# A change to a kernel

A Trainium2 kernel in raw Bass. Each change is traced through the code before it is run; then its result is given, and at the end why.

## The inputs

From the reference program:

~~~python
kernel_name = 'mk_gps_d2_gnn_r32_a1f4c3'
~~~

The reference program's inputs, by name, type and shape:

~~~text
x: float32 [3125, 256]
src: int32 [53125]
dst: int32 [53125]
L0_gnn_eps_down: float32 []
L0_gnn_W1_down: float32 [256, 64]
L0_gnn_lng_down: float32 [64]
L0_gnn_lnb_down: float32 [64]
L0_gnn_W2_down: float32 [64, 256]
L0_gnn_eps_up: float32 []
L0_gnn_W1_up: float32 [256, 64]
L0_gnn_lng_up: float32 [64]
L0_gnn_lnb_up: float32 [64]
L0_gnn_W2_up: float32 [64, 256]
L0_gnn_ln1_g: float32 [256]
L0_gnn_ln1_b: float32 [256]
L0_gnn_ln2_g: float32 [256]
L0_gnn_ln2_b: float32 [256]
L0_gnn_dir_emb: float32 [2, 256]
L0_mix_Wqkv: float32 [768, 256]
L0_mix_ln1_g: float32 [256]
L0_mix_ln1_b: float32 [256]
L0_mix_W1: float32 [256, 256]
L0_mix_b1: float32 [256]
L0_mix_W2: float32 [256, 256]
L0_mix_b2: float32 [256]
L0_mix_ln2_g: float32 [256]
L0_mix_ln2_b: float32 [256]
L0_ffn_gamma: float32 [256]
L0_ffn_beta: float32 [256]
L0_ffn_Wr: float32 [256, 8]
L0_ffn_br: float32 [8]
L0_ffn_W1: float32 [8, 256, 512]
L0_ffn_b1: float32 [8, 512]
L0_ffn_W2: float32 [8, 512, 256]
L0_ffn_b2: float32 [8, 256]
L1_gnn_W1: float32 [256, 256]
L1_gnn_b1: float32 [256]
L1_gnn_W2: float32 [256, 256]
L1_gnn_att_src: float32 [256]
L1_gnn_att_dst: float32 [256]
L1_gnn_b2: float32 [256]
L1_mix_Wq: float32 [256, 256]
L1_mix_Wkv: float32 [512, 256]
L1_mix_Wproj: float32 [256, 256]
L1_mix_bproj: float32 [256]
L1_ffn_gate_w: float32 [256, 16]
L1_ffn_gate_b: float32 [16]
L1_ffn_w1: float32 [16, 256, 512]
L1_ffn_w2: float32 [16, 256, 512]
L1_ffn_w3: float32 [16, 512, 256]
~~~

## The kernel

This version passes the check below. Parts that the changes do not touch are left out, as marked.

~~~python
from contextlib import ExitStack
import concourse.bass as bass
from concourse import mybir
F32 = mybir.dt.float32
F32R = mybir.dt.float32r
BF16 = mybir.dt.bfloat16
F16 = mybir.dt.float16
I32 = mybir.dt.int32
ALU = mybir.AluOpType
ACT = mybir.ActivationFunctionType
AX = mybir.AxisListType
NODES = 3125
EDGES = 53125
C = 256
KC = C // 128
ROWS = 125
TILES = NODES // ROWS
GROUP = 5
GROUPS = TILES // GROUP
GROWS = GROUP * ROWS
HEADS = 8
HD = C // HEADS
HPB = 128 // HD
KVW = 128 + HPB
WIN = 25
WINS = NODES // WIN
WPT = ROWS // WIN
# ... lines 28 to 34 stand in the diff
START = 4
ZERO = range(120, 152)
BANKS = (range(152, 200), range(200, 248))
FRONT_SEMS, ADJ_SEMS, MIX_SEMS, UP_SEMS, ROUTE_SEMS, EXPERTS_SEMS, TAIL1_SEMS, GCN_SEMS, PROJECT_SEMS, GAT_SEMS, SETTLE_SEMS = 25, 30, 48, 16, 26, 30, 14, 10, 15, 16, 48
LN_EPS = 1e-5
PAIRS = ((0, 2), (2, 4), (4, 5))
SPLIT = ((0, 500), (500, 625))
def rows_dma(eng, out, in_, sem):
    eng.dma_start(out[0:DMA_ROWS], in_[0:DMA_ROWS]).then_inc(sem, 16)
    eng.dma_start(out[DMA_ROWS:ROWS], in_[DMA_ROWS:ROWS]).then_inc(sem, 16)
class Banks:
    def __init__(self, nc):
        self.stage, self.armed = 0, 0
        self.zero = [nc.alloc_semaphore(f"from_zero{n}", num=n) for n in ZERO]
        nc.gpsimd.sem_clear(ZERO)
        self.sems = [[nc.alloc_semaphore(f"signal{n}", num=n) for n in bank] for bank in BANKS]
        for bank in BANKS:
            nc.gpsimd.sem_clear(bank)
        self.arm(nc.gpsimd, 2)
        nc.all_engine_barrier()
    def arm(self, eng, count):
        self.armed = count
        eng.sem_clear(BANKS[self.stage % 2])
        for sem in self.sems[self.stage % 2][:count]:
            eng.sem_inc(sem, START)
class Memory:
    def __init__(self, nc, stack, stage, banks):
        self.nc, self.stack, self.stage = nc, stack, stage
        self.unused, self.signals = list(banks.sems[banks.stage % 2][:banks.armed]), {}
        banks.stage += 1
    def sb(self, name, shape, dt=F32):
        return self.stack.enter_context(self.nc.sbuf_tensor(f"{self.stage}_{name}", list(shape), dt))
# ... lines 67 to 84 left out
def layer_norm_affine(dve, nc, src, out, mv, std, rstd, std_ready, value, gain, shift):
    for u in range(GROUP):
        nc.vector.scalar_tensor_tensor(out(u), src(u), mv[:, u, 0:1], gain, ALU.subtract, ALU.mult)
# ... lines 88 to 93 left out
def split3(dve, nc, whole, rest, parts):
    nc.vector.tensor_copy(parts[0], whole)
    dve.drain()
    nc.vector.tensor_tensor(rest, whole, parts[0], ALU.subtract)
# ... lines 98 to 100 left out
    return nc.vector.tensor_tensor(parts[2], rest, parts[1], ALU.subtract)
def split2(dve, nc, whole, parts):
    nc.vector.tensor_copy(parts[0], whole)
    dve.drain()
    return nc.vector.tensor_tensor(parts[1], whole, parts[0], ALU.subtract)
# ... lines 106 to 111 left out
def copy_transposed(nc, dst, banks, fn=ACT.Copy, bias=None):
    for k in range(KC):
        more = {} if bias is None else {"bias": bias[:, k:k + 1]}
        nc.scalar.activation(dst[:, k, 0:4 * ROWS], banks[k][:, 0:4 * ROWS], fn, **more)
        last = nc.scalar.activation(dst[:, k, 4 * ROWS:GROWS], banks[2][:, k * ROWS:(k + 1) * ROWS], fn, **more)
# ... lines 117 to 142 left out
def constants(nc, K):
    with ExitStack() as st:
# ... lines 145 to 148 left out
        def _(pool):
# ... lines 150 to 160 left out
            nc.gpsimd.iota(K.number_row[:], [[1, 128]], base=0, channel_multiplier=0,
# ... lines 162 to 167 left out
def front(nc, K, stage, w_y, y_width, w_kv, w_q, y_scale, x_from=None, x_landed=None, next_sems=0, edges=None):
    with ExitStack() as st:
# ... lines 170 to 227 left out
        def _(dve):
# ... lines 229 to 248 left out
            def normalise(g, b):
# ... lines 250 to 254 left out
                for u in range(GROUP):
                    last = nc.vector.tensor_scalar(xn[:, u, :], K.X[:, g * GROUP + u, :], mv[:, u, 0:1],
                                                   rstd[:, u:u + 1], ALU.subtract, ALU.mult)
                last.then_inc(xn_ready, 1)
            def group(g, b, then):
                for u in range(GROUP):
# ... lines 261 to 265 left out
                    else:
                        nc.vector.tensor_scalar(K.Y[:, t, 0:y_width], y, y_scale[:, bass.ds(t, 1)], None,
# ... lines 268 to 273 left out
                    if edges is not None:
# ... lines 275 to 278 left out
                        if (g, u) == (1, 3):
                            edges.keys(dve)
# ... lines 281 to 289 left out
                tiles = bass.ds(g * GROUP, GROUP)
# ... lines 291 to 297 left out
                for h in range(KC):
                    last = nc.vector.scalar_tensor_tensor(K.QT[:, h, bass.ds(g * GROWS, GROWS)],
# ... lines 300 to 316 left out
        def _(pool):
            K.banks.arm(pool, next_sems)
            def save(g):
                pool.wait_ge(xn_ready, g + 1 + START)
                nc.gpsimd.tensor_copy(K.XN[:, bass.ds(g * GROUP, GROUP), :], xn[:]).then_inc(xn_saved, 1)
            def add(g, b):
                tiles = bass.ds(g * GROUP, GROUP)
# ... lines 324 to 413 left out
class MixDown:
    def __init__(self, nc, stack, D):
        def sb(name, shape):
            return stack.enter_context(nc.sbuf_tensor("md_" + name, list(shape), F32))
# ... lines 418 to 427 left out
    def load(self, sp, sem):
# ... lines 429 to 439 left out
        for n, row in enumerate((D[mix + "ln1_g"], D[mix + "ln2_g"], D[gnn + "ln1_g"], D[gnn + "dir_emb"][0])):
            sp.dma_start(self.wide[:, n, :], row.partition_broadcast(ROWS)).then_inc(sem, 16)
        sp.dma_start(self.flat[:], D[mix + "shift_rows"]).then_inc(sem, 16)
def mix_and_down(nc, K, D):
    W, N = K.md, (TILES + 1) // 2
    WIDE = 2 * ROWS
    with ExitStack() as st:
# ... lines 447 to 456 left out
        row, zr = ([m.sb(f"{n}{i}", (ROWS, 2, C)) for i in range(3)] for n in ("row", "zr"))
# ... lines 458 to 460 left out
        half, crow = m.sb("half", (ROWS, 2)), m.sb("crow", (1, C))
# ... lines 462 to 488 left out
        def _(dve):
# ... lines 490 to 543 left out
            def rows(s):
# ... lines 545 to 549 left out
                v.tensor_tensor(row[s % 3][:, 0:n, :], ps_w[0:ROWS, 0:n * C].rearrange("p (u c) -> p u c", c=C),
                                base[s % 2][:, 0:n, :], ALU.add).then_inc(row_done, 1)
            def relu(s):
                n = tiles(s)[1]
                dve.drain()
                v.tensor_scalar(row[s % 3][:, 0:n, :], row[s % 3][:, 0:n, :], 0.0, None, ALU.max)
            def split(s):
                t, n = tiles(s)
                dve.wait_ge(y_done, s + 1 + START)
                v.tensor_tensor(rest[s % 2][:, 0:n, :], K.Y[:, t:t + n, :], K.Yp[:, t:t + n, 0:64], ALU.subtract)
# ... lines 560 to 562 left out
                v.tensor_tensor(K.Yp[:, t:t + n, 128:192], rest[s % 2][:, 0:n, :], K.Yp[:, t:t + n, 64:128], ALU.subtract)
            dve.drain()
            for s in range(-3, N + 6):
# ... lines 566 to 585 left out
                if live(s):
                    relu(s)
                    moments(s, tiles(s)[1], row[s % 3], ROW)
# ... lines 589 to 595 left out
        def _(act):
# ... lines 597 to 643 left out
            def rows(s):
# ... lines 645 to 647 left out
                normalise(s, zr[s % 3], row[s % 3], ROW, zr_done)
# ... lines 649 to 678 left out
        def _(pool):
            p = nc.gpsimd
            p.memset(half[:], -0.5).then_inc(made, 1)
# ... lines 682 to 684 left out
            def root(s, which):
                n = tiles(s)[1]
                pool.wait_ge(var_ready[which], s + 1 + START)
                p.tensor_tensor(rstd[which][:, s % 4, 0:n], var[which][:, s % 4, 0:n], half[:, 0:n],
# ... lines 689 to 804 left out
                last.then_inc(yy_done, 1)
            pe.wait_ge(made, 2 + START)
            for s in range(-3, N + 6):
                if live(s - 1):
                    up(s - 1)
                if live(s):
                    turn(s, ps_m, z1[s % 2], z1_done, x1t_done, m_done)
                if live(s + 1):
                    rows(s + 1)
                if live(s - 3):
                    turn(s - 3, ps_g, zr[(s - 3) % 3], zr_done, xt_done, g_done)
                if live(s - 4):
                    narrow(s - 4)
                if live(s + 2):
                    attention(s + 2)
                if live(s - 1):
                    out(s - 1)
                if live(s + 2):
                    hidden(s + 2)
class Edges:
    def __init__(self, nc, stack, banks):
        def sb(name, shape, dt=F32):
            return stack.enter_context(nc.sbuf_tensor("edges_" + name, list(shape), dt))
        self.nc = nc
        self.src_i, self.dst_i = sb("src_i", (CH, CHUNKS_PAD), I32), sb("dst_i", (CH, CHUNKS_PAD), I32)
        self.dst_rows_i = sb("dst_rows_i", (128, CHUNK_ROWS), I32)
        self.src_f, self.dst_f = sb("src_f", (CH, CHUNKS_PAD)), sb("dst_f", (CH, CHUNKS_PAD))
        self.dst_rows, self.hi = sb("dst_rows", (128, 4, CH)), sb("hi", (CH, CHUNKS_PAD))
        self.low_all = sb("low", (CH, CHUNKS + FIXED + MORE_MAX))
        self.key_all = sb("key", (CH, CHUNKS + FIXED + MORE_MAX))
# ... lines 835 to 847 stand in the diff
    def load(self, sp, D):
        sp.dma_start(self.src_i[:], D["src_cols"]).then_inc(self.e_in, 16)
        sp.dma_start(self.dst_i[:], D["dst_cols"]).then_inc(self.e_in, 16)
        sp.dma_start(self.dst_rows_i[:], D["dst_rows"]).then_inc(self.e_in, 16)
    def numbers(self):
        p = self.nc.gpsimd
        p.iota(self.key_row[:], [[1, TILES], [TILES, WIN]], base=0, channel_multiplier=0,
               allow_small_or_imprecise_dtypes=True)
        p.iota(self.win_first[:], [[WIN, WINS]], base=0, channel_multiplier=0, allow_small_or_imprecise_dtypes=True)
        p.iota(self.win_key[:], [[WIN * TILES, WINS]], base=0, channel_multiplier=0,
               allow_small_or_imprecise_dtypes=True)
        p.iota(self.win_neg[:], [[-WIN * TILES, WINS + 3]], base=0, channel_multiplier=0,
               allow_small_or_imprecise_dtypes=True)
        p.iota(self.chunk_no[:], [[1, 4]], base=0, channel_multiplier=4,
               allow_small_or_imprecise_dtypes=True).then_inc(self.made, 1)
    def spread_spans(self, pool):
        pool.wait_ge(self.span_ready, 1)
        self.nc.gpsimd.partition_all_reduce(self.span_all[:].rearrange("p a q w -> p (a q w)"),
                                            self.span[:].rearrange("p a q w -> p (a q w)"), 128,
                                            bass.bass_isa.ReduceOp.max).then_inc(self.spread, 1)
    def widen(self, dve):
        v = self.nc.vector
        dve.wait_ge(self.e_in, 48)
        v.tensor_copy(self.src_f[:], self.src_i[:])
        v.tensor_copy(self.dst_f[:], self.dst_i[:])
        v.tensor_copy(self.dst_rows[:].rearrange("p q e -> p (q e)"), self.dst_rows_i[:])
        v.memset(self.low_all[:, CHUNKS_PAD:], -1.0)
        v.memset(self.key_all[:, CHUNKS_PAD:], -1.0)
        dve.wait_ge(self.made, 1)
        v.tensor_scalar(self.rank_up[:], self.chunk_no[:], 1.0, None, ALU.add)
        v.tensor_scalar(self.rank_down[:], self.chunk_no[:], -1.0, float(CHUNK_ROWS), ALU.mult, ALU.add)
        dve.drain()
    def halves(self, dve):
        v = self.nc.vector
        v.tensor_scalar(self.off[:], self.src_f[:], 0.5, 1.0 / ROWS, ALU.add, ALU.mult)
        v.tensor_reduce(self.least[:], self.dst_rows[:], AX.X, ALU.min)
        dve.drain()
        v.tensor_copy(self.hi_i[:], self.off[:])
        v.tensor_reduce(self.most[:], self.dst_rows[:], AX.X, ALU.max)
        dve.drain()
        v.tensor_copy(self.hi[:], self.hi_i[:])
        dve.drain()
    def keys(self, dve):
        v = self.nc.vector
        v.scalar_tensor_tensor(self.off[:], self.hi[:], float(ROWS), self.src_f[:], ALU.mult, ALU.is_gt)
        dve.drain()
        v.tensor_tensor(self.hi[:], self.hi[:], self.off[:], ALU.subtract)
        dve.drain()
        v.scalar_tensor_tensor(self.low, self.hi[:], -float(ROWS), self.src_f[:], ALU.mult, ALU.add)
        v.scalar_tensor_tensor(self.key, self.dst_f[:], float(TILES), self.hi[:], ALU.mult, ALU.add)
    def presence(self, dve):
        v = self.nc.vector
        for q in range(4):
            v.tensor_scalar(self.here[:, q, :], self.win_first[:], float(WIN - 1), self.least[:, q:q + 1],
                            ALU.add, ALU.is_ge)
            v.tensor_scalar(self.here2[:, q, :], self.win_first[:], self.most[:, q:q + 1], None, ALU.is_le)
        dve.drain()
    def spans(self, dve):
        v = self.nc.vector
        v.tensor_tensor(self.here[:], self.here[:], self.here2[:], ALU.mult)
        dve.drain()
        for q in range(4):
            v.tensor_scalar(self.span[:, 0, q, :], self.here[:, q, :], self.rank_up[:, q:q + 1], None, ALU.mult)
            last = v.tensor_scalar(self.span[:, 1, q, :], self.here[:, q, :], self.rank_down[:, q:q + 1], None, ALU.mult)
        last.then_inc(self.span_ready, 1)
    def bounds(self, dve):
        dve.wait_ge(self.spread, 1)
# ... lines 915 to 934 stand in the diff
        E = K.edges
        low_all, key_all, key_row, win_key, table = E.low_all, E.key_all, E.key_row, E.win_key, E.table
        one_s = [m.sb(f"one_s{i}", (CH, FIXED, ROWS), BF16) for i in range(2)]
        one_k = [m.sb(f"one_k{i}", (CH, FIXED, TILES * WIN), BF16) for i in range(2)]
        more_s = [m.sb(f"more_s{i}", (CH, ROWS), BF16) for i in range(2)]
        more_k = [m.sb(f"more_k{i}", (CH, TILES * WIN), BF16) for i in range(2)]
        key_here = [m.sb(f"key_here{w}", (CH, FIXED)) for w in range(WPT)]
        adj = [m.sb(f"tile{i}", (ROWS, TILES, ROWS), BF16) for i in range(2)]
        adj_t = [m.sb(f"tile_t{i}", (ROWS, NODES), BF16) for i in range(2)]
        ps_w = [[m.ps(f"ps_w{i}{j}") for j in range(2)] for i in range(2)]
        ps_t = [m.ps(f"ps_t{i}", (128, 1024), BF16) for i in range(3)]
        ps_d = m.ps("ps_d")
        parts = [m.sb(f"parts{i}", (ROWS, 193)) for i in range(2)]
        two_parts = [m.sb(f"two_parts{i}", (ROWS, 64)) for i in range(2)]
        down_done, parts_ready, half_summed = (
            m.sem(n) for n in ("down_done", "parts_ready", "half_summed"))
        parts_free = m.sem("parts_free")
        turned, turn_used = m.sem("turned"), m.sem("turn_used")
        weights_in = m.sem("weights_in")
        more_ready, more_used = ([m.sem(n + str(i)) for i in range(2)] for n in ("more_ready", "more_used"))
        keyed, one_ready, win_done, win_read, t_done, t_read, stored, t_stored, tile_used = (
            m.sem(n) for n in ("keyed", "one_ready", "win_done", "win_read", "t_done", "t_read",
                               "stored", "t_stored", "tile_used"))
        block = m.block()
        @block.sync
        def _(sp):
            K.md.load(sp, weights_in)
            def store(t, b):
                sp.wait_ge(win_read, t * WPT + WPT + START)
                rows_dma(sp, K.adj[bass.ds(t, 1)].rearrange("t p n -> (t p) n"),
                         adj[b][:].rearrange("p t d -> p (t d)"), stored)
            def store_turned(t, b):
                sp.wait_ge(t_read, t + 1 + START)
                rows_dma(sp, K.adj_t[bass.ds(t, 1)].rearrange("t p n -> (t p) n"), adj_t[b][:], t_stored)
# ... lines 969 to 972 left out
                sp.wait_ge(t_stored, t * 32 + 32 + START)
                sp.nop().then_inc(turn_used, 1)
            def step(t, b):
                store_turned(t - 1, 1 - b)
                landed(t - 1)
                store(t, b)
                turned_landed(t - 1)
            sp.nop().then_inc(tile_used, 2)
            sp.nop().then_inc(turn_used, 2)
            store(0, 0)
            with sp.Fori(0, TILES // 2) as i:
                step(i * 2 + 1, 1)
                step(i * 2 + 2, 0)
            store_turned(TILES - 1, 0)
            landed(TILES - 1)
            turned_landed(TILES - 1)
            sp.wait_ge(weights_in, K.md.LOADS * 16 + START)
        @block.gpsimd
        def _(pool):
            K.banks.arm(pool, MIX_SEMS)
            def sums(t, b, i):
                pool.wait_ge(parts_ready, t + 1 + START)
                pool.wait_ge(parts_free, t + START)
                nc.gpsimd.tensor_tensor(two_parts[b][:], parts[b][:, 0:64], parts[b][:, 64:128],
                                        ALU.add).then_inc(half_summed, 1)
                pool.wait_ge(half_summed, t + 1 + START)
                nc.gpsimd.tensor_tensor(K.AGG[:, t, :], two_parts[b][:], parts[b][:, 128:192], ALU.add)
                nc.gpsimd.tensor_copy(K.DEG[:, bass.ds(t, 1)], parts[b][:, 192:193]).then_inc(parts_free, 1)
            two_by_two(pool, TILES, sums)
# ... lines 1002 to 1014 stand in the diff
                                        key_all[:, bass.ds(first + n + FIXED, 1)], ALU.add,
                                        ALU.is_equal).then_inc(more_ready[half], 1)
                    dve.wait_ge(win_done, win + 1 + START)
                    v.tensor_tensor(one_s[half][:], K.number_row[:, None, 0:ROWS].to_broadcast((CH, FIXED, ROWS)),
                                    low_all[:, bass.ds(first, FIXED)][:, :, None].to_broadcast((CH, FIXED, ROWS)),
                                    ALU.is_equal)
                    dve.wait_ge(keyed, win + 1 + START)
                    for j in range(FIXED):
                        v.tensor_scalar(one_k[half][:, j, :], key_row[:], key_here[w][:, j:j + 1], None,
                                        ALU.is_equal).then_inc(one_ready, 1)
            two_by_two(dve, TILES, tile)
        @block.scalar
        def _(act):
            def keys(t, w):
                win = t * WPT + w
                first = act.value_load(table[:, bass.ds(win, 1)], min_val=0, max_val=CHUNKS)
                nc.scalar.activation(key_here[w][:], key_all[:, bass.ds(first, FIXED)], ACT.Identity,
                                     bias=E.win_neg[:, bass.ds(win, 1)]).then_inc(keyed, 1)
            def window(t, b, w):
                win = t * WPT + w
                act.wait_ge(win_done, win + 3 + START)
                if w == 0:
                    act.wait_ge(tile_used, t + 1 + START)
                for bank, (a, z) in enumerate(((0, 20), (20, 25))):
                    last = nc.scalar.activation(
                        adj[b][:, a:z, w * WIN:(w + 1) * WIN],
                        ps_w[w % 2][bank][0:ROWS, 0:(z - a) * WIN].rearrange("p (s d) -> p s d", d=WIN),
                        ACT.Copy)
                last.then_inc(win_read, 1)
                if w < 2:
                    keys(t, w + 3)
                else:
                    keys(t + 1, w - 2)
            def turned_copy(t, b, n):
                if n == 0:
                    act.wait_ge(t_done, t * 2 + 1 + START)
                    act.wait_ge(turn_used, t + 1 + START)
                nc.scalar.activation(
                    adj_t[b][:, n * 8 * ROWS:(n + 1) * 8 * ROWS].rearrange("p (u s) -> p u s", s=ROWS),
                    ps_t[n][0:ROWS, 0:8 * 128].rearrange("p (u s) -> p u s", s=128)[:, :, 0:ROWS],
                    ACT.Copy).then_inc(turned, 1)
            def parts_copy(t, b):
                act.wait_ge(down_done, t + 1 + START)
                act.wait_ge(parts_free, t - 1 + START)
                nc.scalar.activation(parts[b][:], ps_d[0:ROWS, 0:193], ACT.Copy).then_inc(parts_ready, 1)
            def last_copy(t, b):
                act.wait_ge(t_done, t * 2 + 2 + START)
                nc.scalar.activation(adj_t[b][:, 24 * ROWS:NODES], ps_t[0][0:ROWS, 0:ROWS], ACT.Copy).then_inc(t_read, 1)
            def tile(t, b):
                window(t, b, 0)
                turned_copy(t - 1, 1 - b, 0)
                window(t, b, 1)
                turned_copy(t - 1, 1 - b, 1)
                window(t, b, 2)
                turned_copy(t - 1, 1 - b, 2)
                parts_copy(t - 1, 1 - b)
                last_copy(t - 1, 1 - b)
                window(t, b, 3)
                window(t, b, 4)
            for w in range(3):
                keys(0, w)
            for w in range(WPT):
                window(0, 0, w)
            with act.Fori(0, TILES // 2) as i:
                tile(i * 2 + 1, 1)
                tile(i * 2 + 2, 0)
            for n in range(3):
                turned_copy(TILES - 1, 0, n)
            parts_copy(TILES - 1, 0)
            last_copy(TILES - 1, 0)
        @block.tensor
        def _(pe):
# ... lines 1087 to 1093 stand in the diff
                                            start=start, stop=stop)
                return last
            def window(t, b, i, w):
                win, half = t * WPT + w, (b * WPT + w) % 2
                def fixed(j, start, stop):
                    pe.wait_ge(one_ready, win * FIXED + j + 1 + START)
# ... lines 1100 to 1107 stand in the diff
                fixed(FIXED - 1, False, True).then_inc(win_done, 1)
            def turn(t, b):
                pe.wait_ge(win_read, t * WPT + WPT + START)
                pe.wait_ge(t_read, t + START)
                for s in range(24):
                    last = nc.tensor.transpose(ps_t[s // 8][0:ROWS, (s % 8) * 128:(s % 8) * 128 + ROWS],
                                               adj[b][:, s, :], K.ident_b[0:ROWS, 0:ROWS])
                last.then_inc(t_done, 1)
            def down(t, b):
                pe.wait_ge(parts_ready, t + START)
                for s in range(TILES):
                    last = nc.tensor.matmul(ps_d[0:ROWS, 0:193], adj[b][:, s, :], K.Yp[:, s, 0:193],
                                            start=(s == 0), stop=(s == TILES - 1))
                last.then_inc(down_done, 1)
            def turn_last(t, b):
                pe.wait_ge(turned, t * 3 + 1 + START)
                nc.tensor.transpose(ps_t[0][0:ROWS, 0:ROWS], adj[b][:, 24, :],
                                    K.ident_b[0:ROWS, 0:ROWS]).then_inc(t_done, 1)
            def tile(t, b, i):
                window(t, b, i, 0)
                turn(t - 1, 1 - b)
                window(t, b, i, 1)
                window(t, b, i, 2)
                down(t - 1, 1 - b)
                turn_last(t - 1, 1 - b)
                window(t, b, i, 3)
                window(t, b, i, 4)
            for w in range(WPT):
                window(0, 0, 0, w)
# ... lines 1137 to 1142 left out
def load_tiles(sp, buffers, source, arrived, used, loaded=False):
    def load(t, c):
        rows_dma(sp, buffers[c], source[bass.ds(t, 1)].rearrange("t p n -> (t p) n"), arrived[c])
# ... lines 1146 to 1164 left out
        def sb(name, shape):
            return stack.enter_context(nc.sbuf_tensor("gu_" + name, list(shape), F32))
# ... lines 1167 to 1181 left out
def gin_up(nc, K):
    cuts = [(a, min(a + 500, NODES)) for a in range(0, NODES, 500)]
    W = K.gu
    with ExitStack() as st:
# ... lines 1186 to 1209 left out
        def _(pe):
            def tile(t):
                pe.wait_ge(arrived[t % 8], (t // 8 + (t % 8 >= 4)) * 32 + START)
                for half in range(2):
                    for n, (a, z) in enumerate(cuts):
                        last = nc.tensor.matmul(ps[n][:, 0:z - a], K.Yp[:, t, half * 128:half * 128 + 128],
                                                adj_t[t % 8][:, a:z], start=(t == 0 and half == 0),
                                                stop=(t == TILES - 1 and half == 1))
                        if t == TILES - 1 and half == 1:
# ... lines 1219 to 1235 left out
        def _(dve):
# ... lines 1237 to 1247 left out
            for i in range(7):
                n = min(4, TILES - 4 * i)
                dve.wait_ge(turned, i + 1 + START)
                v.tensor_reduce(K.AGG[:, 4 * i:4 * i + n, :],
                                ps[i][0:ROWS, 0:n * 128].rearrange("p (t i f) -> p t f i", i=2, f=64),
                                AX.X, ALU.add)
# ... lines 1254 to 1279 left out
class Slots:
    def __init__(self, nc, m, K, X, banks, hots):
        self.nc, self.K, self.X = nc, K, X
        E, S = X.n, X.slot_tiles
        self.pick = m.sb("pick", (ROWS, TILES, 2, E))
        self.gate = m.sb("gate", (ROWS, TILES, 2))
        self.both = m.sb("both", (ROWS, TILES, E))
        self.below = m.sb("below", (ROWS, ROWS))
        self.keep, self.total, self.run = (m.sb(n, (ROWS, E, TILES)) for n in ("keep", "total", "run"))
        self.base, self.base_i = m.sb("base", (ROWS, 4, E)), m.sb("base_i", (ROWS, E), I32)
        self.place, self.picked = m.sb("place", (ROWS, TILES, E)), m.sb("picked", (ROWS, TILES, 2, E))
        self.slot_f, self.slot = m.sb("slot_f", (ROWS, TILES, 2)), m.sb("slot", (ROWS, TILES * 2), I32)
        self.tile_no = m.sb("tile_no", (ROWS, S))
        self.passed, self.owner = m.sb("passed", (1, S, E)), m.sb("owner", (1, S))
        self.turn = m.sb("turn", (1, 3, S))
        self.part_i, self.part = m.sb("part_i", (ROWS, 2, TILES * 2), I32), m.sb("part", (ROWS, 2, TILES * 2))
# ... lines 1296 to 1303 left out
        nc, X, L0 = self.nc, self.X, self.X.layer == 0
# ... lines 1305 to 1314 left out
    def count(self, pe):
        nc, K, X = self.nc, self.K, self.X
        E, S = X.n, X.slot_tiles
# ... lines 1318 to 1320 left out
        nc.tensor.matmul(self.ps_p[0:ROWS, 0:TILES * E], self.below[:], flat, start=True, stop=True)
        nc.tensor.matmul(self.ps_s[0:ROWS, 0:TILES * E], K.ones[0:ROWS, 0:ROWS], flat, start=True,
# ... lines 1323 to 1332 left out
    def find(self, dve):
        nc, K, X, L0 = self.nc, self.K, self.X, self.X.layer == 0
        v, E = nc.vector, X.n
# ... lines 1336 to 1348 left out
        v.tensor_copy(total[:], ps_s[0:ROWS, 0:TILES * E].rearrange("p (t e) -> p e t", e=E))
# ... lines 1350 to 1354 left out
        v.tensor_tensor(total[:], run[:], total[:], ALU.subtract)
# ... lines 1356 to 1365 left out
        v.tensor_tensor(base[:, 3, :], base[:, 2, :], base[:, 0, :], ALU.subtract)
        v.tensor_tensor(place[:], ps_p[0:ROWS, 0:TILES * E].rearrange("p (t e) -> p t e", e=E),
                        total[:].rearrange("p e t -> p t e"), ALU.add)
        v.tensor_tensor(passed[:], tile_no[0:1].unsqueeze(2).broadcast_to([1, X.slot_tiles, E]),
                        base[0:1, 2, :].unsqueeze(1).broadcast_to([1, X.slot_tiles, E]), ALU.is_ge)
        dve.drain()
        v.tensor_tensor(place[:], place[:], base[:, 3, :].unsqueeze(1).broadcast_to([ROWS, TILES, E]), ALU.add)
        v.tensor_reduce(owner[:], passed[:], AX.X, ALU.add)
        dve.drain()
        v.tensor_scalar(owner[:], owner[:], float(E - 1), None, ALU.min)
# ... lines 1376 to 1378 left out
        else:
            v.tensor_scalar(turn[:, 0, :], owner[:], float(X.ring), -float(X.ring), ALU.is_ge, ALU.mult)
# ... lines 1381 to 1385 left out
            v.tensor_copy(K.ends[:, 0:E], base[0:1, 0, :])
# ... lines 1387 to 1391 left out
        v.tensor_reduce(slot_f[:], picked[:], AX.X, ALU.add)
# ... lines 1393 to 1401 left out
        def hots(g, b, i):
            at = bass.ds(g * (GROUP * 2), GROUP * 2)
            tiles = bass.ds(g * GROUP, GROUP)
            v.tensor_tensor(hot[:], K.number_f[0:ROWS, 0:X.slot_tiles].unsqueeze(1).broadcast_to(wide_high),
                            part[:, 0, at].unsqueeze(2).broadcast_to(wide_high), ALU.is_equal)
            if not isinstance(g, int) or g >= 2:
                dve.wait_ge(self.hot_used, g - 1 + START)
            v.tensor_tensor(low_hot[b][:], K.number_f[0:ROWS, :].unsqueeze(1).broadcast_to(wide_low),
                            part[:, 1, at].unsqueeze(2).broadcast_to(wide_low), ALU.is_equal)
# ... lines 1411 to 1427 left out
        v.tensor_scalar(empty, found[:, 0, :], 0.0, spare[:], ALU.is_equal, ALU.mult)
        if L0:
            v.tensor_scalar(from_, found[:, 0, :], float(NODES + 1), -float(NODES), ALU.is_ge, ALU.mult)
# ... lines 1431 to 1438 left out
def hot_buffers(m, X):
    S = X.slot_tiles
    return (m.sb("hot", (ROWS, GROUP * 2, S)), [m.sb(f"low_hot{i}", (ROWS, GROUP * 2, 128)) for i in range(2)],
            [m.sb(f"high_hot{i}", (ROWS, GROUP * 2, 2, S)) for i in range(2)])
def settle(nc, K, D, X):
    W, E, N = K.gu, X.n, (TILES + 1) // 2
    WIDE = 2 * ROWS
    with ExitStack() as st:
        m = Memory(nc, st, "settle", K.banks)
        wr, bias = m.sb("wr", (128, KC, E)), m.sb("bias", (ROWS, E))
        hid, row, zr, z = ([m.sb(f"{n}{i}", (ROWS, 2, w)) for i in range(3)]
                           for n, w in (("hid", 64), ("row", C), ("zr", C), ("z", C)))
# ... lines 1451 to 1456 left out
        half, factor, offset = (m.sb(n, (ROWS, 3, 2)) for n in ("half", "factor", "offset"))
        logit = m.sb("logit", (ROWS, TILES, E))
# ... lines 1459 to 1463 left out
        counts, found = m.ps("counts"), m.ps("found")
        ps_l = [m.ps("ps_l"), found]
        room = K.XN[:].rearrange("p t c -> p (t c)")
        H, S = GROUP * 2, X.slot_tiles
# ... lines 1468 to 1473 left out
        slots = Slots(nc, m, K, X, (counts[:, 0:TILES * E], counts[:, TILES * E:2 * TILES * E], found),
# ... lines 1475 to 1507 left out
        def _(dve):
# ... lines 1509 to 1525 left out
            def rows(s, step):
# ... lines 1527 to 1530 left out
                v.tensor_tensor(row[s % 3][:, 0:n, :], ps_w[s % 2][0:ROWS, 0:n * C].rearrange("p (u c) -> p u c", c=C),
                                K.X1[:, t:t + n, :], ALU.add).then_inc(w_used, 1)
                dve.drain()
                v.tensor_scalar(row[s % 3][:, 0:n, :], row[s % 3][:, 0:n, :], 0.0, None, ALU.max)
                dve.drain()
                return moments(s, step, lambda u: row[s % 3][:, u, :], ROW)
            def sums(s, step):
# ... lines 1538 to 1541 left out
            def choose(s):
                t, n = tiles(s)
                dve.wait_ge(l_done, s + 1 + START)
                v.tensor_tensor(logit[:, t:t + n, :], ps_l[s % 2][0:ROWS, 0:n * E].rearrange("p (u e) -> p u e", e=E),
                                bias[:].unsqueeze(1).broadcast_to([ROWS, n, E]), ALU.add).then_inc(l_used, 1)
# ... lines 1547 to 1555 left out
            for s in range(N + 9):
# ... lines 1557 to 1564 left out
                if live(s - 6):
                    last = sums(s - 6, s)
# ... lines 1567 to 1569 left out
            v.tensor_tensor(gap[:], top[:, :, 1], top[:, :, 0], ALU.subtract).then_inc(gap_ready, 1)
            v.tensor_copy(at_f[:], top_at[:])
            dve.drain()
            for n in range(2):
                v.tensor_tensor(slots.pick[:, :, n, :], K.number_f[0:ROWS, 0:E].unsqueeze(1).broadcast_to([ROWS, TILES, E]),
                                at_f[:, :, n:n + 1].broadcast_to([ROWS, TILES, E]), ALU.is_equal)
# ... lines 1576 to 1584 left out
        def _(act):
# ... lines 1586 to 1613 left out
            def rows(s, step):
                if s >= 3:
                    act.wait_ge(added, s - 2 + START)
                normalise(s, step, zr[s % 3], lambda u: row[s % 3][:, u, :], ROW, zr_done)
# ... lines 1618 to 1638 left out
        def _(pool):
            p = nc.gpsimd
            p.memset(half[:], -0.5)
# ... lines 1642 to 1647 left out
            def root(step):
# ... lines 1649 to 1655 left out
                p.tensor_tensor(rstd[:, at], var[:, at], half[:], ALU.pow).then_inc(rooted, 1)
# ... lines 1657 to 1684 left out
        def _(pe):
# ... lines 1686 to 1711 left out
            def logits(s):
# ... lines 1713 to 1716 left out
                for u in range(n):
                    for k in range(KC):
                        last = nc.tensor.matmul(ps_l[s % 2][0:ROWS, u * E:(u + 1) * E],
# ... lines 1720 to 1733 left out
def route(nc, K, D, X, sums):
    E = X.n
    with ExitStack() as st:
        m = Memory(nc, st, "route1", K.banks)
        wr = m.sb("wr", (128, KC, E))
        bias = m.sb("bias", (ROWS, E))
        stats, mv = m.sb("stats", (ROWS, GROUP, 6)), m.sb("mv", (ROWS, GROUP, 2))
        var_eps, std, rstd = (m.sb(n, (ROWS, GROUP)) for n in ("var_eps", "std", "rstd"))
        row = [m.sb(f"row{i}", (ROWS, GROUP, C)) for i in range(2)]
        xt = [m.sb(f"xt{i}", (128, KC, GROWS)) for i in range(2)]
        logit = m.sb("logit", (ROWS, TILES, E))
# ... lines 1745 to 1758 left out
        def _(sp):
# ... lines 1760 to 1766 left out
            sp.dma_start(sums[NODES:NODES + ROWS], K.X[:, 0, :]).then_inc(kept, 16)
            sp.dma_start(sums[NODES + ROWS:NODES + 128], K.X[0:128 - ROWS, 0, :]).then_inc(kept, 16)
            for g in range(GROUPS):
                tiles = slice(g * GROUP, (g + 1) * GROUP)
                rows_dma(sp, sums[0:NODES].rearrange("(t p) c -> p t c", p=ROWS)[:, tiles, :], K.X[:, tiles, :], kept)
                sp.wait_ge(row_ready, g + 1 + START)
                rows_dma(sp, K.rows_dram[g * GROUP:(g + 1) * GROUP].rearrange("t p c -> p t c"), row[g % 2], saved)
# ... lines 1774 to 1785 left out
        def _(dve):
            v = nc.vector
            def prepare(g):
# ... lines 1789 to 1796 left out
                for u in range(GROUP):
                    last = v.tensor_scalar(row[g % 2][:, u, :], K.X[:, g * GROUP + u, :], mv[:, u, 0:1],
                                           rstd[:, u:u + 1], ALU.subtract, ALU.mult)
                last.then_inc(row_ready, 1)
            def choose(g):
                lo = g * GROUP
                dve.wait_ge(l_done, g + 1 + START)
                v.tensor_tensor(logit[:, lo:lo + GROUP, :],
                                ps_l[g % 2][0:ROWS, 0:GROUP * E].rearrange("p (u e) -> p u e", e=E),
                                bias[:].unsqueeze(1).broadcast_to([ROWS, GROUP, E]), ALU.add).then_inc(l_used, 1)
# ... lines 1807 to 1819 left out
            v.tensor_tensor(gap[:], top[:, :, 1], top[:, :, 0], ALU.subtract).then_inc(gap_ready, 1)
# ... lines 1821 to 1823 left out
            for n in range(2):
                v.tensor_tensor(pick[:, :, n, :], K.number_f[0:ROWS, 0:E].unsqueeze(1).broadcast_to([ROWS, TILES, E]),
                                at_f[:, :, n:n + 1].broadcast_to([ROWS, TILES, E]), ALU.is_equal)
# ... lines 1827 to 1854 left out
        def _(pe):
            pe.wait_ge(w_in, 32 + START)
            def turn(g):
                pe.wait_ge(row_ready, g + 1 + START)
                pe.wait_ge(xt_ready, g + START)
                transpose_group(nc, K, row[g % 2], ps_t).then_inc(t_done, 1)
            def logits(g):
# ... lines 1862 to 1864 left out
                for u in range(GROUP):
                    for k in range(KC):
                        last = nc.tensor.matmul(ps_l[g % 2][0:ROWS, u * E:(u + 1) * E],
# ... lines 1868 to 1876 left out
def in_steps(eng, count, first, step):
    first()
# ... lines 1879 to 1885 left out
def experts(nc, K, D, X, sums, next_sems, landed_x=None):
    L0, H = X.layer == 0, X.hidden
    HB = H // 128
    with ExitStack() as st:
# ... lines 1890 to 1908 left out
        def place_of(eng, t):
            return eng.value_load(K.place[:, bass.ds(t, 1)], min_val=0, max_val=X.ring - 1)
        @block.sync
        def _(sp):
            for e in range(X.ring, X.n):
                end = sp.value_load(K.ends[:, e - X.ring:e - X.ring + 1], min_val=0, max_val=X.slot_tiles)
# ... lines 1915 to 1930 left out
        def _(pool):
            table = K.rows_dram.rearrange("t p c -> (t p) c")
            def gather(t):
# ... lines 1934 to 1936 left out
                nc.gpsimd.indirect_dma_start(
                    out=rows[t % 8][:], out_offset=None, in_=table,
                    in_offset=bass.IndirectOffsetOnAxis(ap=K.slot_src[:, t:t + 1], axis=0)).then_inc(rows_in[t % 8], 16)
            def scatter(t):
                pool.wait_ge(out_ready, t + 1 + START)
                carry(pool, tick)
                nc.gpsimd.indirect_dma_start(
                    out=sums[:], out_offset=bass.IndirectOffsetOnAxis(ap=K.slot_dst[:, t:t + 1], axis=0),
# ... lines 1945 to 1959 left out
        def _(pe):
# ... lines 1961 to 1987 left out
            def first():
# ... lines 1989 to 1997 left out
            in_steps(pe, X.slot_tiles, first, step)
        @block.scalar
        def _(act):
# ... lines 2001 to 2019 left out
            def copy_down(t, r):
# ... lines 2021 to 2026 left out
                nc.scalar.activation(downs[r % 2][:], X.downs[:, bass.ds(place, 1), :].rearrange("p e w -> p (e w)"),
                                     ACT.Copy).then_inc(down_copied, 1)
            def first():
# ... lines 2030 to 2041 left out
            in_steps(act, X.slot_tiles, first, step)
        @block.vector
        def _(dve):
            def copy_up(t, r):
                place = place_of(dve, t)
                if not L0:
                    loads = dve.value_load(K.loads[:, bass.ds(t, 1)], min_val=0, max_val=X.n - X.ring)
# ... lines 2049 to 2053 left out
                for n in range(len(X.ups)):
                    last = nc.vector.tensor_copy(ups[r % 2][n][:],
                                                 X.ups[n][:, bass.ds(place, 1), :].rearrange("p e w -> p (e w)"))
# ... lines 2057 to 2064 left out
            def result(t, r):
# ... lines 2066 to 2068 left out
                share = K.slot_gate[:, bass.ds(t, 1)]
# ... lines 2070 to 2085 left out
            def first():
# ... lines 2087 to 2100 left out
            in_steps(dve, X.slot_tiles, first, step)
def mix_tail_l1(nc, K, D):
    with ExitStack() as st:
# ... lines 2104 to 2130 left out
        def _(pool):
            K.banks.arm(pool, GCN_SEMS)
            def copy(g, b):
                pool.wait_ge(a_done, (g - 1) * GROUP + START)
                nc.gpsimd.tensor_copy(qt[b][:], K.QT[:, :, bass.ds(g * GROWS, GROWS)]).then_inc(qt_ready, 1)
            after_first(pool, copy)
        @block.vector
        def _(dve):
# ... lines 2139 to 2157 left out
            def project(g, b, then):
                tiles = bass.ds(g * GROUP, GROUP)
# ... lines 2160 to 2205 left out
def gcn(nc, K, D):
    with ExitStack() as st:
# ... lines 2208 to 2243 left out
        def _(dve):
            dve.wait_ge(b_in, 16 + START)
            def tile(t, b, i):
# ... lines 2247 to 2251 left out
                nc.vector.scalar_tensor_tensor(acc[:], acc[:], K.DINV[:, bass.ds(t, 1)], bias[:], ALU.mult, ALU.add)
# ... lines 2253 to 2256 left out
def gat_project(nc, K, D):
    with ExitStack() as st:
# ... lines 2259 to 2261 left out
        row = [m.sb(f"row{i}", (ROWS, GROUP, C)) for i in range(2)]
# ... lines 2263 to 2285 left out
        def _(pool):
            K.banks.arm(pool, GAT_SEMS)
            def copy(g, b):
                pool.wait_ge(t_done, (g - 1) + START)
                nc.gpsimd.tensor_copy(row[b][:], K.XN[:, bass.ds(g * GROUP, GROUP), :]).then_inc(row_ready, 1)
            after_first(pool, copy)
        @block.scalar
        def _(act):
            with act.Fori(0, GROUPS) as g:
# ... lines 2295 to 2297 left out
                for bank, (lo, hi) in enumerate(SPLIT):
                    last = nc.scalar.activation(K.SRC[:, bass.ds(g * GROWS + lo, hi - lo)], ps_s[bank][0:ROWS, 0:hi - lo],
# ... lines 2300 to 2302 left out
        def _(dve):
# ... lines 2304 to 2309 left out
            with dve.Fori(0, GROUPS) as g:
# ... lines 2311 to 2319 left out
                tiles = bass.ds(g * GROUP, GROUP)
# ... lines 2321 to 2323 left out
        def _(pe):
            pe.wait_ge(w_in, 48 + START)
            def group(g, b):
                rows = row[b]
# ... lines 2328 to 2350 left out
def gat(nc, K, D):
    quads = [(a, min(a + 4, TILES)) for a in range(0, TILES, 4)]
    NQ = len(quads)
    with ExitStack() as st:
# ... lines 2355 to 2381 left out
        def _(dve):
            v = nc.vector
            def own_loop(t, b, c, use):
                dve.wait_ge(arrived[c], (use - 1) * 32 + START)
                own = cnt[c][:, bass.ds(t * ROWS, ROWS)]
                v.tensor_tensor(own, own, K.ident_b[0:ROWS, 0:ROWS], ALU.add)
                v.tensor_copy(cell(b, dst), K.AT_DST[:, bass.ds(t, 1)])
            def mask(c):
                v.tensor_scalar(absent[:], cnt[c][:], 0.0, -1e30, ALU.is_equal, ALU.mult)
# ... lines 2391 to 2395 left out
            def shifts(b):
                v.scalar_tensor_tensor(cell(b, low), cell(b, top), 0.2, cell(b, top), ALU.mult, ALU.max)
                dve.drain()
                v.tensor_tensor(cell(b, shift1), cell(b, dst), cell(b, low), ALU.subtract)
                v.scalar_tensor_tensor(cell(b, shift5), cell(b, dst), 0.2, cell(b, low), ALU.mult,
                                       ALU.subtract).then_inc(scored, 1)
# ... lines 2402 to 2517 left out
def program(nc, D, result):
    X0, X1 = Experts(0), Experts(1)
    slots = 128 * max(X0.slot_tiles, X1.slot_tiles)
    K = Kept()
    K.D = D
    K.adj = nc.dram_tensor("adjacency", (TILES, ROWS, TILES * ROWS), BF16).ap()
    K.adj_t = nc.dram_tensor("adjacency_t", (TILES, ROWS, NODES), BF16).ap()
    K.rows_dram = nc.dram_tensor("expert_rows", (TILES, ROWS, C), F32).ap()
    K.pair = nc.dram_tensor("pair", (2 * NODES + 128, C), F32).ap()
    K.banks = Banks(nc)
    for n, X in enumerate((X0, X1)):
        X.rows_in, X.scattered = K.banks.zero[12 * n:12 * n + 8], K.banks.zero[12 * n + 8:12 * n + 12]
    with ExitStack() as all_:
        def sb(stack, name, shape, dt=F32):
            return stack.enter_context(nc.sbuf_tensor(name, list(shape), dt))
        K.X = sb(all_, "X", (ROWS, TILES, C))
        K.ident_f, K.ident_b = sb(all_, "ident_f", (128, 128)), sb(all_, "ident_b", (128, 128), BF16)
        K.number_row, K.number_f = sb(all_, "number_row", (128, 128), F16), sb(all_, "number_f", (128, 128))
        K.zeros, K.ones = sb(all_, "zeros", (1, 512)), sb(all_, "ones", (128, 128))
        K.DEG, K.DINV, K.AT_DST = (sb(all_, n, (ROWS, TILES)) for n in ("DEG", "DINV", "AT_DST"))
        K.slot_gate = sb(all_, "slot_gate", (128, slots // 128))
        K.slot_src, K.slot_dst = (sb(all_, n, (128, slots // 128), I32) for n in ("slot_src", "slot_dst"))
        K.place, K.loads, K.ends = (sb(all_, n, (1, 64), I32) for n in ("place", "loads", "ends"))
        K.kv = sb(all_, "kv", (128, KC, KVW))
        constants(nc, K)
        K.ffn_cols = sb(all_, "ffn_cols", (128, 2, KC))
        with ExitStack() as layer:
            K.XN, K.Y = sb(layer, "XN", (ROWS, TILES, C)), sb(layer, "Y", (ROWS, TILES, C))
            whole = K.Y
            with ExitStack() as first:
                K.Y, K.AGG = whole[:, :, 0:64], whole[:, :, 64:128]
                K.gu = GinUp(nc, first, D)
# ... lines 2550 to 2562 left out
                X0.keep(first, sb)
# ... lines 2564 to 2583 left out
def lay_out(inputs):
# ... lines 2585 to 2603 left out
    for name, e in (("src", src), ("dst", dst)):
        cols = np.full(CHUNKS_PAD * CH, NODES, np.int32)
        cols[:EDGES] = e
        a[name + "_cols"] = np.ascontiguousarray(cols.reshape(CHUNKS_PAD, CH).T)
    rows = np.full(CHUNK_ROWS * CH, NODES, np.int32)
    rows[:EDGES] = dst
    a["dst_rows"] = rows.reshape(128, 4 * CH)
# ... lines 2611 to 2623 left out
~~~

## The check

Each version is built for the chip and then run in the instruction-level simulator with its race detector on. The run must end, and the outputs must be finite and agree with the reference within bounds. A version can fail by a data race, a semaphore race, a deadlock, NaN or inf, wrong values, a read of memory that it has not written, or a refusal by the build. The simulator fills memory that was never written with NaN and refuses most reads of bytes that still belong to an earlier tile. The race detector takes semaphore waits and drains, with what follows from them, as order. Queue order serves between TensorE's matmuls and transposes, except in the row-tile case below; on another engine it does not order a compute instruction's write after an earlier compute instruction's read, whatever the distance. It also counts as data races, when nothing orders them, two engines on one PSUM bank and 32-partition quadrant, reads included; two matmuls from different row tiles of one tiling mode into one bank and quadrant; and two Pool instructions in which different Q7 cores both read or both write the same 16 partitions, the cores being counted from each operand's start partition. A wait on an engine's compute instruction covers its earlier compute instructions. Most reads of SBUF or PSUM bytes last written under another tensor's name are refused, padding included.

## Change 1, to the kernel above

~~~diff
--- before.py
+++ after.py
@@ -28,7 +28,7 @@
 CH = 128
 CHUNKS = -(-EDGES // CH)
 CHUNKS_PAD = CHUNKS + 4
-FIXED = 4
+FIXED = 3
 MORE_MAX = CHUNKS
 CHUNK_ROWS = 512
 DMA_ROWS = 112
@@ -835,13 +835,15 @@
         self.low, self.key = self.low_all[:, 0:CHUNKS_PAD], self.key_all[:, 0:CHUNKS_PAD]
         self.hi_i, self.off = sb("hi_i", (CH, CHUNKS_PAD), I32), sb("off", (CH, CHUNKS_PAD))
         self.least, self.most = sb("least", (128, 4)), sb("most", (128, 4))
-        self.win_first, self.most_chunks = sb("win_first", (128, WINS)), sb("most_chunks", (1, 1))
+        self.win_first = sb("win_first", (128, WINS))
         self.chunk_no = sb("chunk_no", (128, 4))
         self.rank_up, self.rank_down = sb("rank_up", (128, 4)), sb("rank_down", (128, 4))
         self.here, self.here2 = sb("here", (128, 4, WINS)), sb("here2", (128, 4, WINS))
         self.span, self.span_all = sb("span", (128, 2, 4, WINS)), sb("span_all", (128, 2, 4, WINS))
         self.ends, self.row = sb("ends", (1, 2, WINS)), sb("row", (1, 2, WINS))
-        self.table = sb("table", (1, WINS + 4), I32)
+        self.table = sb("table", (1, WINS + 3), I32)
+        self.more, self.earlier = sb("more", (1, WINS), I32), sb("earlier", (1, WINS), I32)
+        self.counts, self.sums, self.one = sb("counts", (1, WINS)), sb("sums", (1, WINS)), sb("one", (1, WINS))
         self.key_row = sb("key_row", (CH, TILES * WIN), F16)
         self.win_key, self.win_neg = sb("win_key", (CH, WINS)), sb("win_neg", (CH, WINS + 3))
         self.e_in, self.made, self.span_ready, self.spread = banks.zero[25:29]
@@ -915,20 +917,25 @@
         self.nc.vector.tensor_reduce(self.ends[:], self.span_all[0:1].rearrange("p a q w -> p a w q"), AX.X, ALU.max)
         dve.drain()
     def chunks(self, dve):
-        v, row, table, most = self.nc.vector, self.row, self.table, self.most_chunks
+        v, row, table, counts, sums = self.nc.vector, self.row, self.table, self.counts, self.sums
         v.tensor_scalar(row[:, 0, :], self.ends[:, 1, :], -1.0, float(CHUNK_ROWS), ALU.mult, ALU.add)
+        v.memset(self.one[:], 1.0)
+        v.memset(table[:, WINS:WINS + 3], 0)
         dve.drain()
         v.tensor_scalar(row[:, 0, :], row[:, 0, :], float(CHUNKS), None, ALU.min)
         dve.drain()
         v.tensor_tensor(row[:, 1, :], self.ends[:, 0, :], row[:, 0, :], ALU.subtract)
         v.tensor_copy(table[:, 0:WINS], row[:, 0, :])
         dve.drain()
-        v.tensor_reduce(most[:], row[:, 1, :], AX.X, ALU.max)
-        dve.drain()
-        v.tensor_scalar(most[:], most[:], -float(FIXED), 1.0, ALU.add, ALU.max)
-        dve.drain()
-        v.memset(table[:, WINS:WINS + 3], 0)
-        v.tensor_copy(table[:, WINS + 3:WINS + 4], most[:])
+        v.tensor_scalar(counts[:], row[:, 1, :], -float(FIXED), 1.0, ALU.add, ALU.max)
+        dve.drain()
+        v.tensor_copy(self.more[:], counts[:])
+        for half in range(2):
+            v.tensor_tensor_scan(sums[:, half::2], self.one[:, half::2], counts[:, half::2], 0.0, ALU.mult, ALU.add)
+        dve.drain()
+        v.tensor_tensor(sums[:], sums[:], counts[:], ALU.subtract)
+        dve.drain()
+        v.tensor_copy(self.earlier[:], sums[:])
 def build_adjacency(nc, K, D):
     with ExitStack() as st:
         m = Memory(nc, st, "adj", K.banks)
@@ -1002,13 +1009,14 @@
         @block.vector
         def _(dve):
             v = nc.vector
-            more = dve.value_load(table[:, WINS + 3:WINS + 4], min_val=1, max_val=MORE_MAX)
             def tile(t, b, i):
                 for w in range(WPT):
                     win, half = t * WPT + w, (b * WPT + w) % 2
                     first = dve.value_load(table[:, bass.ds(win, 1)], min_val=0, max_val=CHUNKS)
+                    more = dve.value_load(E.more[:, bass.ds(win, 1)], min_val=1, max_val=MORE_MAX)
+                    earlier = dve.value_load(E.earlier[:, bass.ds(win, 1)], min_val=0, max_val=2 * CHUNKS)
                     with dve.Fori(0, more) as n:
-                        dve.wait_ge(more_used[half], (i * WPT + (b * WPT + w) // 2) * more + n + 1 + START)
+                        dve.wait_ge(more_used[half], earlier + n + 1 + START)
                         v.tensor_scalar(more_s[half][:], K.number_row[:, 0:ROWS],
                                         low_all[:, bass.ds(first + n + FIXED, 1)], None, ALU.is_equal)
                         v.tensor_scalar(more_k[half][:], key_row[:], win_key[:, bass.ds(win, 1)],
@@ -1087,7 +1095,6 @@
             pe.nop().then_inc(win_done, 2)
             pe.nop().then_inc(more_used[0], 1)
             pe.nop().then_inc(more_used[1], 1)
-            more = pe.value_load(table[:, WINS + 3:WINS + 4], min_val=1, max_val=MORE_MAX)
             def add(banks, ones, keys, start, stop):
                 for bank, (a, z) in enumerate(SPLIT):
                     last = nc.tensor.matmul(banks[bank][0:ROWS, 0:z - a], ones, keys[:, a:z],
@@ -1100,8 +1107,10 @@
                     return add(ps_w[w % 2], one_s[half][:, j, :], one_k[half][:, j, :], start, stop)
                 pe.wait_ge(win_read, (win if w == 0 else win - 1) + START)
                 fixed(0, True, False)
+                more = pe.value_load(E.more[:, bass.ds(win, 1)], min_val=1, max_val=MORE_MAX)
+                earlier = pe.value_load(E.earlier[:, bass.ds(win, 1)], min_val=0, max_val=2 * CHUNKS)
                 with pe.Fori(0, more) as n:
-                    pe.wait_ge(more_ready[half], (i * WPT + (b * WPT + w) // 2) * more + n + 1 + START)
+                    pe.wait_ge(more_ready[half], earlier + n + 1 + START)
                     add(ps_w[w % 2], more_s[half][:], more_k[half][:], False, False).then_inc(more_used[half], 1)
                 for j in range(1, FIXED - 1):
                     fixed(j, False, False)
~~~

### Trace

1. The hunks in order.
 - `FIXED = 4` becomes `FIXED = 3`. This alters the shapes of `low_all`, `key_all`, `one_s`, `one_k` and `key_here`, and the `one_ready` counts.
 - `Edges.__init__`: `most_chunks` goes, `table` shrinks from WINS+4 to WINS+3, and `more`, `earlier` (I32) and `counts`, `sums`, `one` (F32) are added, each (1, WINS).
 - `chunks`: the global maximum is replaced by a per-window count and a prefix sum over each window parity.
 - Vector block: `more` and `earlier` are loaded per window, and the `more_used` wait uses `earlier + n + 1 + START`.
 - Tensor block: the single load goes, the same two loads come in per window, and the `more_ready` wait changes likewise.

2. Sizes. CHUNKS = ceil(53125/128) = 416, CHUNKS_PAD = 420, WINS = 125. `low_all` is now 416+3+416 = 835 columns wide. The largest fixed read is `bass.ds(first, FIXED)` at first = 416, columns 416 to 418. The largest loop read is `first + n + FIXED` with n < more = max(count-3, 1). It is at most first+count-1, or first+3 = 419 when more is 1. `widen` fills columns from 420 by memset, and `keys` writes 0 to 419. The bounds hold.

3. `table` has 128 columns. `keys(t + 1, w - 2)` at t = 24, w = 2 to 4 reads windows 125 to 127. `v.memset(table[:, WINS:WINS + 3], 0)` writes exactly those, so nothing unwritten is read.

4. Does `chunks` order its own steps? `one` is written before the first drain and read by the scan four drains later. `counts` is written, drained, then read by the copy into `more` and by the two scans. The scans write the disjoint even and odd columns of `sums`; a drain precedes the in-place subtraction and another precedes the copy to `earlier`. Every dependent pair has a drain between. All operands are on partition 0 in SBUF. The last copy has no drain after it in the printed lines. Its readers are in the next stage's block, and the stage boundary is not printed.

5. Is the prefix sum right? With `initial` 0.0, multiply by `one`, then add `counts`, the scan gives the inclusive sum over its own half; subtracting `counts` leaves the sum of earlier windows of the same half. The code's half is `(b * WPT + w) % 2` = (5b+w)%2, and b equals t's parity, so half = win % 2 with win = 5t+w. This matches `half::2`. The sums are small integers, exact in fp32.

6. Semaphore totals. Before window win, PE has added 1 (the nop) + `earlier` to `more_used[half]`, above START. DVE's wait for n is `earlier + n + 1 + START`, which means that all earlier uses of this half, and n uses in this window, are done. PE's wait on `more_ready[half]`, `earlier + n + 1 + START`, means that fill n of this window is done. The counts agree for any mix of `more` values. A count that agrees says nothing yet about who runs first.

7. Order within a window, which matters when `more` exceeds 1. DVE runs `with dve.Fori(0, more) as n:` to its end. Only then does it wait on `win_done`, write `one_s`, wait on `keyed`, and write `one_k` with `.then_inc(one_ready, 1)`. PE runs `fixed(0, True, False)` first, whose wait is `one_ready, win * FIXED + j + 1 + START`, and only afterwards enters `pe.Fori(0, more)`.

8. By hand with more = 1: DVE waits `more_used` ≥ earlier+1+START, met by the previous use of that half; it fills `more_s`/`more_k`, leaves the loop and fills `one_s`/`one_k`. PE passes `fixed(0)`, uses the one extra chunk, and goes on. No cycle.

9. By hand with more = 2: DVE does n = 0. For n = 1 it waits `more_used[half]` ≥ earlier+2+START, one more than has been given before this window. The only source is PE's extra matmul for n = 0 of this same window. PE stands in `fixed(0)`, needing `one_ready` ≥ win*3+1+START. Earlier windows gave exactly win*3 increments, and the next comes from DVE after the loop it is stuck in. The `pe.nop()` for `more_used` was a single credit, spent on the first use; there is one `more_s` per half. Neither side can move.

10. Does any window have more ≥ 2 now? That needs a span of at least 5 chunks. `presence` and `spans` give each window the range from its first to its last chunk. With edges ordered by destination, 125 windows share 53125 edges, averaging 425 = 3×128 + 41. Neighbouring windows share a chunk except at an aligned boundary, so spans total about 416+124 = 540, an average of 4.3. An average above 4 forces some window to at least 5. For equal windows: window 0 starts at offset 0 and spans 4; window 1 at 41 spans 4; window 2 at 82, 82+425 = 507, spans 4; window 3 at 123, 548, spans 5. There counts = 5-3 = 2. Unordered edges would only make spans longer.

11. Why did the earlier version not meet this? Its `more` was max(most-4, 1), which is 1 while no window spans more than 5, and its order of instructions was the same. Passing is consistent with a maximum span of 5, for which the old value is 1 and the new value is 2. So lowering FIXED to 3 is what first makes the extra loop run twice.

12. Remaining places. `for j in range(1, FIXED - 1)` gives j = 1, and `fixed(FIXED - 1, ...)` gives j = 2; three `one_ready` increments a window match `win * FIXED`. ACT writes `key_here[w]` with 3 columns. `earlier`'s bound of 832 exceeds the sum for one half, which is at most a few hundred when edges are ordered. Space grows by some 2.5 KB a partition in `Edges` and shrinks in the `one_*` buffers. Added register loads per window raise register use; the Trainium skill does not say how many registers an engine has.

13. Weighing. Indices, prefix sums and drains close. The two-trip extra loop does not: DVE's second fill waits for PE, and PE's first fixed matmul waits for DVE's fixed one-hots. It holds on every schedule, since both are queue orders with one credit, and it is met within the first few windows. The forecast is a hang; a build refusal over registers is the smaller alternative.

Verdict before the run: it deadlocks (chance of passing: 4 in 100).

### Result

The version deadlocked.

~~~text
DeadlockException: Deadlock detected!
simulate(): machine quiescent with 11 timeline(s) still parked — deadlock:
  The program has branches, so an instruction said to be still to come may never run.
  Core 0: PL is stuck at I-1183 (RegisterAlu, just before kernel.py:1003): signal153 (Sem153) is 4 and must be >= 5. ACT I-2541 (Activation, kernel.py:1067) would add 1, but comes 57 instructions after I-2379, where ACT is stuck; 16 more instructions would add to it.
  Core 0: ACT is stuck at I-2379 (Activation, kernel.py:1047): signal165 (Sem165) is 8 and must be >= 9. PL I-5265 (EventSemaphore, just before kernel.py:688) would add 4, but comes 84 instructions after I-1183, where PL is stuck; 38 more instructions would add to it.
  Core 0: SP is stuck at I-1034 (DMACopy, kernel.py:43): signal166 (Sem166) is 6 and must be >= 9. PL I-5266 (EventSemaphore, just before kernel.py:688) would add 4, but comes 85 instructions after I-1183, where PL is stuck; 125 more instructions would add to it.
  Core 0: PE is stuck at I-2859 (Matmult, kernel.py:1100): signal164 (Sem164) is 10 and must be >= 11. PL I-5264 (EventSemaphore) would add 4, but comes 83 instructions
~~~

## Trying a fix

Step 9 found it. PE's line: signal164, likely `one_ready`, is 10 and needs 11 = 2*3 + 0 + 1 + START: `fixed(0)` of window 2. The message is cut before DVE. DVE must fill the fixed one-hots before its extra loop; PE's `start=True` must stay first.

~~~diff
--- before.py
+++ after.py
@@ -1016,11 +1016,4 @@
                     more = dve.value_load(E.more[:, bass.ds(win, 1)], min_val=1, max_val=MORE_MAX)
                     earlier = dve.value_load(E.earlier[:, bass.ds(win, 1)], min_val=0, max_val=2 * CHUNKS)
-                    with dve.Fori(0, more) as n:
-                        dve.wait_ge(more_used[half], earlier + n + 1 + START)
-                        v.tensor_scalar(more_s[half][:], K.number_row[:, 0:ROWS],
-                                        low_all[:, bass.ds(first + n + FIXED, 1)], None, ALU.is_equal)
-                        v.tensor_scalar(more_k[half][:], key_row[:], win_key[:, bass.ds(win, 1)],
-                                        key_all[:, bass.ds(first + n + FIXED, 1)], ALU.add,
-                                        ALU.is_equal).then_inc(more_ready[half], 1)
                     dve.wait_ge(win_done, win + 1 + START)
                     v.tensor_tensor(one_s[half][:], K.number_row[:, None, 0:ROWS].to_broadcast((CH, FIXED, ROWS)),
@@ -1031,4 +1024,11 @@
                         v.tensor_scalar(one_k[half][:, j, :], key_row[:], key_here[w][:, j:j + 1], None,
                                         ALU.is_equal).then_inc(one_ready, 1)
+                    with dve.Fori(0, more) as n:
+                        dve.wait_ge(more_used[half], earlier + n + 1 + START)
+                        v.tensor_scalar(more_s[half][:], K.number_row[:, 0:ROWS],
+                                        low_all[:, bass.ds(first + n + FIXED, 1)], None, ALU.is_equal)
+                        v.tensor_scalar(more_k[half][:], key_row[:], win_key[:, bass.ds(win, 1)],
+                                        key_all[:, bass.ds(first + n + FIXED, 1)], ALU.add,
+                                        ALU.is_equal).then_inc(more_ready[half], 1)
             two_by_two(dve, TILES, tile)
         @block.scalar
~~~

With `one_ready` given first, PE passes `fixed(0)`, consumes extra chunk 0 and raises `more_used[half]`, which releases DVE's second fill. Counts and tile sizes stay. The new waits before the loop, on `win_done` and `keyed`, depend only on earlier windows, so no new cycle appears. What remains is a fault hidden behind the hang, such as the undrained copy into `earlier` or wrong sums; the trace's arithmetic makes that the smaller risk. Chance of passing: 88 in 100.

The patched version passed the check.

The run confirms the cure: PE gets `fixed(0)` before DVE's second fill. It was not run on a chip. The cause's "must fill the fixed one-hots" is too strong: only slice j = 0 has to precede the loop. The wait on `keyed, win + 1 + START` counts this window's own `keys`, which ACT issues before its first copy or after its copy of window win - 3, so it closes no cycle. The first extra fill now comes after both waits. The printed lines show no other place to mend.

## Why change 1 failed

The rule is the code's own wait cycle: one `more_s`/`more_k` buffer per half gives one credit, so a second fill needs the PE's first extra matmul, and whatever that matmul waits for has to be issued before the second fill's wait. The same order stood in the passing kernel, protected by `FIXED = 4` while the global `more` stayed 1.

A chip would hang too (not run): the Trainium skill's page on debugging hangs lists an unsatisfiable set of semaphore waits.

The trace in hindsight. Step 9 decided it, with step 10 supplying the second trip; both hold. The equal-window example in step 10 put the first five-chunk window at 3; the drawn edges put the stop at window 2, and the example was only an illustration. Step 10's numbers rested on edges ordered by destination, but its last sentence covers unordered edges. Step 11's maximum span of 5 is more than consistent with passing: the old order would have hung on any longer span, and the second trip at window 2 needs a span of at least 5. The result settles step 12's register doubt, since the version built. The last copy in step 4 still has no printed drain after it, but the patched version leaves it alone and passed, so the order its readers need likely comes from left-out lines.

To carry over. When a change makes a fill loop take more trips than its buffers give credits, run by hand, on producer and consumer, the first trip that has to wait for a release: check that whatever the consumer needs before that release is issued before the producer's wait for it.
